# A change to a kernel

A Trainium2 kernel in raw Bass. Each change is traced through the code before it is run; then its result is given, and at the end why.

## The inputs

From the reference program:

~~~python
kernel_name = 'mk_adaln_ffn_d2_seqx_r4_59dd1c'
~~~

The reference program's inputs, by name, type and shape:

~~~text
x: float32 [8, 256, 512]
itok_Bx257_0_4111: int32 [8, 257]
itok_B_37_3939: int32 [8]
itok_B_0_6: int32 [8]
L0_cond_Wq: float32 [512, 512]
L0_cond_Wk: float32 [256, 512]
L0_cond_Wv: float32 [256, 512]
L0_cond_Wo: float32 [512, 512]
L0_cond_q_norm_scale: float32 [64]
L0_cond_k_norm_scale: float32 [64]
L0_cond_k_blocks: float32 [4112, 4, 16, 64]
L0_cond_v_blocks: float32 [4112, 4, 16, 64]
L0_ffn_gate_w: float32 [8, 512]
L0_ffn_W: float32 [512, 512]
L0_ffn_atoms: float32 [64, 4096]
L0_ffn_expert_atom_weights: float32 [8, 64]
L0_ffn_importance: float32 [8, 4096]
L0_ffn_mask_idx: int32 [4096]
L1_cond_W: float32 [512, 512]
L1_cond_A: float32 [8, 16, 512]
L1_cond_Bm: float32 [8, 512, 16]
L1_cond_scalings: float32 [8]
L1_ffn_gate_w: float32 [512, 8]
L1_ffn_fc1_w: float32 [8, 512, 512]
L1_ffn_fc1_b: float32 [8, 512]
L1_ffn_fc2_w: float32 [8, 512, 512]
L1_ffn_fc2_b: float32 [8, 512]
L1_ffn_alpha: float32 [8]
~~~

## The kernel

This version passes the check below. Parts that the changes do not touch are left out, as marked.

~~~python
import itertools
import numpy as np
import concourse.bass as bass
from concourse import mybir
from contextlib import ExitStack
F32 = mybir.dt.float32
BF16 = mybir.dt.bfloat16
I32 = mybir.dt.int32
ALU = mybir.AluOpType
ACT = mybir.ActivationFunctionType
AX = mybir.AxisListType.X
P = 128
NB, T, D = 8, 256, 512
N = NB * T
NT = N // P
KC = D // P
# ... lines 17 to 21 left out
NJ = 2 * WIN
NC = NJ // P
KW = WIN + P
# ... lines 25 to 27 left out
RMS_EPS = 1e-6
THETA = 10000.0
NE = 8
NS = 4096
# ... lines 32 to 37 stand in the diff
CELLS = D * D
MW = 3
DX = D + 4
DG = D + NE
# ... lines 42 to 45 left out
def words(region, off, dims, dt=F32, parts=P):
    n = int(np.prod(dims))
    a = region[0:parts, off:off + n]
    if dt != F32:
        a = a.bitcast(dt)
    if len(dims) == 1:
        return a
    names = "abcd"[:len(dims)]
    return a.rearrange(f"p ({' '.join(names)}) -> p {' '.join(names)}",
                       **{c: int(d) for c, d in zip(names[1:], dims[1:])})
def program(nc, d):
    ctx = ExitStack()
    with ctx:
        def sb(name, shape, dt=F32):
            return ctx.enter_context(nc.sbuf_tensor(name, shape, dt))
        def sem(name):
            return ctx.enter_context(nc.semaphore(name))
# ... lines 63 to 66 left out
        R3 = sb("R3", [P, NT * DX])
        R4 = sb("R4", [P, NT * DX])
# ... lines 69 to 77 left out
        mask_bc = words(R1, 12288, [NS], I32)
        table_bc = words(R3, 0, [BLK + NB * NBLK + 24], I32)
        hits = words(R3, 2112, [NC, 3, NB * SW])
        jrow_i = words(R3, 6500, [NJ], I32)
        win = words(R3, 7012, [NB, SB])
        eqk = words(R3, 7276, [NB, 9])
# ... lines 84 to 90 stand in the diff
        atoms = words(R4, KC * DG + 4096, [NS // 2])
        wkv = words(R2, 0, [KC, D])
        tabk_a = words(R2, 5888, [NT, HD])
        tabk_b = words(R2, 6912, [NT, HD])
# ... lines 95 to 99 left out
        xt = [words(region, base, [KC, 4 * P]) for region, base in ((R2, 10752), (R1, 8192), (R1, 10240))]
        kv_out = [words(R2, base, [D]) for base in (12800, 13312, 4096, 4608)]
# ... lines 102 to 104 left out
        sq = [words(R2, base, [KD]) for base in (14848, 15104, 5120, 5376)]
# ... lines 106 to 112 left out
        prob_t = [words(R2, base, [4, NJ // P - 1, P]) for base in (7424, 14336)]
        mask = words(R2, 8960, [2, KW])
        beyond = words(R2, 9728, [NJ])
        o_t = [words(R2, base, [KC, P]) for base in (10240, 15872)]
        stage = [words(R2, 10752 + 1024 * s, [1024]) for s in range(2)]
        w_o = words(R4, 0, [KC, DG])
        w0_t = words(R4, KC * DG, [KC, D])
        kv = [words(R4, KC * DG + 2048 + 2048 * s, [NC, D]) for s in range(2)]
        m_w = words(R1, 0, [KC, NE, D])
        a_rows = words(R3, 0, [NT, DX])
        xs_in = [words(R3, base, [DX]) for base in (0, DX, 2056, 2056 + DX)]
        xs_t = [words(R3, 1032 + 512 * s, [KC, P]) for s in range(2)]
        h_t = [words(R3, 2056 + 512 * s, [KC, P]) for s in range(2)]
        y_sb = [words(R3, 3088 + 512 * s, [D]) for s in range(2)]
        fc1_s = [words(R3, 4112 + 2048 * s, [KC, D]) for s in range(2)]
        yb = [words(R4, 512 * s, [D]) for s in range(2)]
        fc1 = words(R2, 0, [KC, NE, D])
        fc2 = words(R1, 0, [KC, NE, D])
        b2_bc = words(R4, 4096, [NE, D])
        x_row = [words(R3, 512 * s, [D]) for s in range(2)]
        y1 = [words(R3, 1024 + 512 * s, [D]) for s in range(2)]
        x1 = [words(R3, 3072 + 512 * s, [D]) for s in range(2)]
        x1_t = [words(R3, 4096 + 512 * s, [KC, P]) for s in range(2)]
        xa_t = [words(R3, 5120 + 128 * s, [P]) for s in range(2)]
        w1_t = words(R3, 5376, [KC, DG])
        lora_a = words(R3, 5376 + KC * DG, [KC, P])
        lora_b = sb("lora_b", [P, DG])
        zrow = sb("zrow", [P, DX])
        end_i = sb("end_i", [P, NE], I32)
        x2_rows = words(R4, 0, [NT, DX])
# ... lines 143 to 146 left out
        masks = sb("masks", [P, (KW + NJ) // 2])
        band = words(masks, 0, [KW // 2], BF16)
        jrow = words(masks, KW // 2, [NJ // 2], BF16)
# ... lines 150 to 152 left out
        lens_i = sb("lens_i", [P, NB], I32)
        ints = sb("ints", [P, 64], I32)
# ... lines 155 to 159 left out
        adapt_i = sb("adapt_i", [P, NB], I32)
# ... lines 161 to 163 left out
        iot = sb("iot", [P, 64], I32)
        iof = sb("iof", [P, 64])
# ... lines 166 to 178 left out
        old_idx = sb("old_idx", [P, 2 * NB], I32)
        new_idx = sb("new_idx", [P, NC * NB], I32)
        ms_i = sb("ms_i", [P, ST], I32)
        ms_f = sb("ms_f", [P, ST])
        cell_i = sb("cell_i", [P, ST], I32)
        cell_j = sb("cell_j", [P, ST], I32)
# ... lines 185 to 218 left out
        w_row = sb("w_row", [P, 2])
        tok_i = sb("tok_i", [P, 2], I32)
        selb16 = sb("selb16", [P, 2, NE], BF16)
        run = sb("run", [P, NE])
# ... lines 223 to 236 stand in the diff
            a = ps[:, b, :]
            if dims is None:
                return a
            n = int(np.prod(dims))
            a = ps[:, b, 0:n]
            if len(dims) == 1:
                return a
            return a.rearrange("p (a b) -> p a b", b=int(dims[-1]))
        S = {}
# ... lines 246 to 252 stand in the diff
                     "l_tx l_xt l_mm l_ye l_st k_in k_tx k_xt k_w k_m1 k_hg k_m2 k_ye k_yb k_st "
                     "c_in c_x1 c_tx c_xt c_xa c_xe c_h c_x2 c_g c_st").split():
            S2[name] = sem2(name)
# ... lines 256 to 264 left out
        NO, NF, NM, NL = (len(USES[k]) for k in ("open", "first", "mid", "last"))
        def uses(B):
            kind = "open" if B < 0 else "first" if B == 0 else "mid" if B < NB - 1 else "last" if B < NB else "after"
            base = 0 if B < 0 else NO if B == 0 else NO + NF + NM * (min(B, NB - 1) - 1) + (NL if B == NB else 0)
            return {x: base + n for n, x in enumerate(USES[kind])}
# ... lines 270 to 276 stand in the diff
                end = eng.value_load(end_i[0:1, e:e + 1], min_val=0, max_val=ROWS - P * NE)
                eng.dma_start(rows_d[bass.ds(end, P), :], zrow[:]).then_inc(S["zrows"], 16)
        @block.sync
        def _(sp):
# ... lines 281 to 310 left out
            xs_end = rows_d[NE * REGION:ROWS, :].rearrange("(p a) n -> p a n", p=P)
# ... lines 312 to 349 left out
            for b in range(NB):
# ... lines 351 to 357 left out
                for c in (b, b + 1) if b == 6 else (b,) if b < 6 else ():
                    sp.dma_start(a0[c], x0[c]).then_inc(S["acc_z"], 16)
                    sp.dma_start(a1[c], zero[:, 0:T // P * D]).then_inc(S["acc_z"], 16)
                if b in (1, 2):
                    e = 4 * (b - 1)
                    sp.dma_start(xs_end[:, e:e + 4, :], zero[:, 0:DX].unsqueeze(1).broadcast_to([P, 4, DX])).then_inc(S["zdone"], 16)
# ... lines 364 to 373 left out
            def rows_of(t, slots=BOTH):
                return [sp.value_load(row_i[0:1, bass.ds(t + s, 1)], min_val=0, max_val=ROWS - P) for s in slots]
            def fetch(row, b, load):
                sp.dma_start(xs_in[b], rows_d[bass.ds(row, P), :]).then_inc(load, 16)
            def rows0(i, b, slots=BOTH):
                rows = rows_of(2 * i + 4, slots)
                sp.wait_ge(S["l_mt"], i + 1)
                for s in slots:
                    sp.wait_ge(S2["l_tx"][s], i + 1)
                    fetch(rows[s], b + s, S4["l_in"][b + s])
            def rows1(i, slots=BOTH):
                rows = rows_of(2 * i + 2, slots)
                sp.wait_ge(S["k_mt"], i + 1)
# ... lines 387 to 400 stand in the diff
            rows0(PAIRS - 3, 2, LAST)
            acc_v = [d[f"acc{x}"].rearrange("(t p) n -> p t n", p=P) for x in range(2)]
            out_v = d["out"].rearrange("(t p) n -> p t n", p=P)
# ... lines 404 to 406 left out
            for s in range(2):
                sp.wait_ge(S2["l_st"][s], 16 * ((NTILE + 1 - s) // 2))
            for s in range(2):
                load_sums(s, s)
            def x_io(c0, c1):
                with sp.Fori(c0, c1) as i:
                    for s in range(2):
                        sp.wait_ge(S2["c_x1"][s], i + 1)
                        load_sums(2 * i + 2 + s, s)
                        sp.dma_start(out_v[:, 2 * i + s, :], x1[s]).then_inc(S2["c_st"][s], 16)
            x_io(0, NT // 2 - 1)
            for s in range(2):
                sp.wait_ge(S2["c_x1"][s], NT // 2)
# ... lines 420 to 441 stand in the diff
            po.memset(table_bc[:, BLK + NB * NBLK:], 0)
            po.drain()
            po.affine_select(out=ident[:], in_=ident[:], compare_op=ALU.not_equal, fill=1.0, base=0,
                             pattern=[[-1, P]], channel_multiplier=1)
# ... lines 446 to 453 left out
            po.affine_select(out=tri[:], in_=tri[:], compare_op=ALU.is_gt, fill=0.0, base=0,
                             pattern=[[1, P]], channel_multiplier=-1)
            po.affine_select(out=band[:], in_=band[:], compare_op=ALU.is_gt, fill=1.0, base=0,
                             pattern=[[1, KW]], channel_multiplier=-1)
            po.drain()
            po.affine_select(out=band[:], in_=band[:], compare_op=ALU.is_ge, fill=1.0, base=WIN,
                             pattern=[[-1, KW]], channel_multiplier=1)
# ... lines 461 to 463 left out
            def step(ins):
                n = next(root_steps)
                ins.then_inc(S["step"], 1)
                po.wait_ge(S["step"], n)
            def inverse_roots(src, out, k):
                x, y, t = nw_x[:, 0:k], nw_y[:, 0:k], nw_t[:, 0:k]
                step(po.tensor_scalar(x, src, 1.0 / HD, RMS_EPS, ALU.mult, ALU.add))
                step(po.tensor_scalar(y.bitcast(I32), x.bitcast(I32), -0.5, 1597463007.0, ALU.mult, ALU.add))
                for n in range(3):
                    step(po.tensor_tensor(t, y, y, ALU.mult))
                    step(po.tensor_tensor(t, t, x, ALU.mult))
                    step(po.tensor_scalar(t, t, -0.5, 1.5, ALU.mult, ALU.add))
                    if n < 2:
                        step(po.tensor_tensor(y, y, t, ALU.mult))
# ... lines 478 to 497 left out
            def scales(b):
                po.wait_ge(S["q_ss"], 2 * b + 2)
                step(inverse_roots(ssq[:], nw_y[:], 16))
# ... lines 501 to 535 left out
            for b in range(1, NB):
# ... lines 537 to 554 left out
                for n in range(4):
                    if b >= 2:
                        if n == 0:
                            po.wait_ge(S["r_slot"], b - 1)
                        send(a_rows, 2 * b - 4 + n // 2, n % 2, S["xs_sc"])
# ... lines 560 to 562 left out
            for b in (NB - 2, NB - 1):
                po.wait_ge(S["r_slot"], b + 1)
                for t in (2 * b, 2 * b + 1):
                    if t == NT - 1:
                        po.wait_ge(S["e_row"], 2)
                    for c in range(2):
                        send(a_rows, t, c, S["xs_sc"])
            def accumulate(sums, made, stored):
                for t in range(NTILE):
# ... lines 572 to 581 left out
            po.wait_ge(S["acc_z"], 32 * NB)
            accumulate((d["acc0"], d["acc1"]), S2["l_ye"], S2["l_st"])
            for b in range(NB):
                if b == NB - 2:
                    po.dma_start(b1_rows, d["b1"].rearrange("(r p) -> r p", p=P)).then_inc(S["b1_d"], 16)
                for s in range(2):
                    po.wait_ge(S2["c_x2"][s], b + 1)
                po.wait_ge(S["r_slot"], NB + b + 1)
# ... lines 590 to 592 left out
            for s in range(2):
                po.wait_ge(S2["c_st"][s], 16 * (NT // 2))
            accumulate((d["out"], d["out"]), S2["k_ye"], S2["k_st"])
            for s in range(2):
                po.wait_ge(S2["k_st"][s], 16 * ((NTILE + 1 - s) // 2))
        @block.tensor
        def _(pe):
# ... lines 600 to 633 left out
            def dots(B, j, s):
                wait(pe, S["s_mx"], 16 * B + 2 * j - 2)
                for u in (2 * j, 2 * j + 1):
                    qt, h = u // NH, HEADS[u % NH]
                    g = h // 2
                    base, p, jj = 64 * (g % 2), g // 2, (g // 2) * 2 + h % 2
                    pe.matmul(ps[:, 2 + u % 4, 0:KW], q_t[s][base:base + 64, jj, qt * P:(qt + 1) * P],
                              k_t[s][base:base + 64, p, qt * P:qt * P + KW], start=True, stop=True).then_inc(S["s_dot"], 1)
# ... lines 642 to 682 left out
            def count(at, n):
                wait(pe, S["r_sel"], n)
# ... lines 685 to 772 left out
            pe.wait_ge(S["r_ok"], 1)
# ... lines 774 to 782 left out
            def layer0(h, odd, now, after):
                i = 2 * h + odd
                es = [pe.value_load(ex_i[0:1, bass.ds(2 * i + s, 1)], min_val=0, max_val=NE - 1) for s in now]
                for s in now:
                    pe.wait_ge(S2["l_xt"][s], i + 1)
                    wait(pe, S2["l_ye"][s], i)
                    chunks(ps[:, 2 + s, :], lambda k: xs_t[s][:, k, :], lambda k: m_w[:, k, es[s], :]
                           ).then_inc(S2["l_mm"][s], 1)
                    if s in after:
# ... lines 792 to 798 stand in the diff
            layer0(PAIRS // 2 - 1, 1, LAST, ())
            pe.wait_ge(S["w5"], 48)
            pe.wait_ge(S["w1_ok"], 1)
# ... lines 802 to 805 left out
            def count1(n, more=True):
                wait(pe, S["r_sel"], NB + n)
# ... lines 808 to 810 left out
                pe.matmul(ps[:, 3, P + 2 * NE:P + 4 * NE], ones[:], sel, start=True, stop=True).then_inc(S["c_rt"], 1)
            def linear(i, first, more):
                for s in range(2):
                    pe.wait_ge(S2["c_xt"][s], i + 1)
                    wait(pe, S2["c_xe"][s], i)
                    if s == 1 and not first:
                        wait(pe, S["c_rtc"], i - 1)
                    chunks(ps[:, 2 + s, 0:P], lambda k: lora_a[:, k, :], lambda k: x1_t[s][:, k, :]).then_inc(S2["c_xa"][s], 1)
                for s in range(2):
# ... lines 820 to 825 left out
                    chunks(ps[:, 6 + s, 0:DG - D // 2], lambda k: x1_t[s][:, k, :], lambda k: w1_t[:, k, D // 2:DG], last=False)
                    pe.matmul(ps[:, 6 + s, 0:DG - D // 2], xa_t[s], lora_b[:, D // 2:DG], start=False, stop=True
# ... lines 828 to 833 left out
            with pe.Fori(1, NT // 2 - 1) as i:
# ... lines 835 to 837 left out
            pe.wait_ge(S["b1_d"], 16)
            pe.wait_ge(S2["c_x2"][0], NT // 2)
            pe.transpose(ps[:, 4, 0:NE * KC], b1_rows, ident[0:NE * KC, 0:NE * KC]).then_inc(S["b1_p"], 1)
            pe.wait_ge(S["r_ok"], 2)
            pe.wait_ge(S["fc1_d"], 32 * KC)
            pe.wait_ge(S["fc2_d"], 32 * KC)
            def layer1(i, now, after):
                es = [pe.value_load(ex_i[0:1, bass.ds(2 * i + s, 1)], min_val=0, max_val=NE - 1) for s in now]
                for s in now:
                    pe.wait_ge(S2["k_xt"][s], i + 1)
                    pe.wait_ge(S2["k_w"][s], i + 1)
                    wait(pe, S2["k_hg"][s], i)
                    for c in range(KC):
                        m = chunks(ps[:, 2 + s, c * P:(c + 1) * P], lambda k: fc1_s[s][:, k, c * P:(c + 1) * P],
                                   lambda k: xs_t[s][:, k, :])
                    m.then_inc(S2["k_m1"][s], 1)
                for s in after:
                    turn_x2(i + 1, s)
                for s in now:
                    pe.wait_ge(S2["k_hg"][s], i + 1)
                    wait(pe, S2["k_yb"][s], i)
                    chunks(ps[:, 6 + s, :], lambda k: h_t[s][:, k, :], lambda k: fc2[:, k, es[s], :]
# ... lines 860 to 866 stand in the diff
        @block.scalar
        def _(ac):
            chunked = "(k p) n -> p k n"
# ... lines 870 to 904 left out
            def copy_bank(b, dst):
                return ac.activation(dst, ps[:, b, :] if len(dst.shape) == 2 else ps[:, b, :].rearrange("p (a b) -> p a b", b=P),
# ... lines 907 to 972 left out
            ac.activation(w_o[:, :, D:DG], ps[:, 1, 0:KC * NE].rearrange("p (a b) -> p a b", b=NE), ACT.Copy)
            ac.activation(w1_g[:].rearrange("p a b -> p (a b)"), ps[:, 1, 64:64 + KC * NE], ACT.Copy)
            ac.activation(eaw_t[:], ps[:, 1, 192:192 + NE], ACT.Copy)
            ac.activation(lora_b[:, D:DG], ps[:, 1, 128:128 + NE], ACT.Copy).then_inc(S["pre_c"], 1)
# ... lines 977 to 982 left out
            evac(NB - 1, 15)
            o_out(NB - 1, 1, uses(NB - 1)["h1"] + 1)
            ac.wait_ge(S["e_lg"], 1)
# ... lines 986 to 992 stand in the diff
            fc1_v = d["fc1"].rearrange("e (k p) n -> p k e n", p=P)
            def load_fc(dst, src, m, signal):
                k, e = m // 2, slice(NE // 2 * (m % 2), NE // 2 * (m % 2 + 1))
                ac.dma_start(dst[:, k, e], src[:, k, e]).then_inc(signal, 16)
            def layer0(i, slots=BOTH):
                for s in slots:
                    ac.wait_ge(S2["l_tx"][s], i + 1)
                    wait(ac, S2["l_mm"][s], i)
                    ac.activation(xs_t[s].rearrange(flat), ps[:, s, :], ACT.Copy).then_inc(S2["l_xt"][s], 1)
                ac.wait_ge(S["l_f"], i + 1)
                ac.activation(ew[:], ew_in[:], ACT.Exp).then_inc(S["l_ex"], 1)
# ... lines 1004 to 1009 stand in the diff
                    ac.dma_start(lora_a, d["a_t"].rearrange(chunked, p=P)).then_inc(S["w5"], 16)
                    ac.dma_start(lora_b[:, 0:D], d["b_t"]).then_inc(S["w5"], 16)
            with ac.Fori(2 * KC, PAIRS - 1) as i:
                layer0(i)
            layer0(PAIRS - 1, LAST)
            for s in range(2):
                ac.wait_ge(S2["l_st"][s], 16 * ((NTILE + 1 - s) // 2))
# ... lines 1017 to 1021 left out
            def x2_out(i, s):
# ... lines 1023 to 1026 left out
                if s == 0:
                    ac.wait_ge(S["r_sel"], NB + i)
                ac.activation(lg[:, s, :], ps[:, 6 + s, D // 2:DG - D // 2], ACT.Copy).then_inc(S2["c_x2"][s], 1)
            def soft(i):
                ac.wait_ge(S["r_l"], i + 1)
                ac.activation(ew[:, 0, :], diff[:], ACT.Exp).then_inc(S["r_lexp"], 1)
# ... lines 1033 to 1042 left out
            for i in range(KC):
                outs(i)
                load_fc(fc2, fc2_v, 2 * i, S["fc2_d"])
                load_fc(fc2, fc2_v, 2 * i + 1, S["fc2_d"])
            with ac.Fori(KC, NT // 2 - 1) as i:
# ... lines 1048 to 1054 stand in the diff
            ac.activation(b1_t.rearrange(flat), ps[:, 4, 0:NE * KC], ACT.Copy)
            ac.drain()
            ac.wait_ge(S["r_ok"], 2)
            ac.wait_ge(S["fc1_d"], 32 * KC)
            def weights(i, s):
                e = ac.value_load(ex_i[0:1, bass.ds(2 * i + s, 1)], min_val=0, max_val=NE - 1)
                wait(ac, S2["k_m1"][s], i)
                ac.activation(fc1_s[s], fc1[:, :, e, :], ACT.Copy).then_inc(S2["k_w"][s], 1)
            def gelu(i, now, after):
                for s in now:
                    e = ac.value_load(ex_i[0:1, bass.ds(2 * i + s, 1)], min_val=0, max_val=NE - 1)
                    ac.wait_ge(S2["k_m1"][s], i + 1)
                    wait(ac, S2["k_m2"][s], i)
                    for c in range(KC):
                        g = ac.activation(h_t[s][:, c, :], ps[:, 2 + s, c * P:(c + 1) * P], ACT.Gelu, bias=b1_t[:, e, c:c + 1])
                    g.then_inc(S2["k_hg"][s], 1)
                    if s in after:
# ... lines 1072 to 1078 stand in the diff
        @block.vector
        def _(ve):
            TT, TS, CP = ve.tensor_tensor, ve.tensor_scalar, ve.tensor_copy
            def red(out, in_, op=ALU.max):
                return ve.tensor_reduce(out, in_, AX, op)
            ve.wait_ge(S["rope_d"], 16 * 2)
            ve.wait_ge(S["consts"], 1)
            CP(iof[:, 0:33], iot[:, 0:33])
            CP(lens[:], lens_i[:])
            ve.drain()
            CP(part[:, 0:1], iof[:, 32:33])
            ve.drain()
            for h in range(2):
                TS(pos[:, h:NT:2], lens[:], part[:, 0:1], float(P * h), ALU.add, ALU.add)
            ve.drain()
            TT(ang, pos[:].unsqueeze(2).broadcast_to([P, NT, HD // 2]), inv_f[:].unsqueeze(1).broadcast_to([P, NT, HD // 2]), ALU.mult)
            ve.drain()
            TS(ang2, ang, float(np.float32(1 / (2 * np.pi))), 12582912.0, ALU.mult, ALU.add)
            ve.drain()
            TS(ang2, ang2, 12582912.0, None, ALU.subtract)
            ve.drain()
            c1 = 6.28125
            c2 = float(np.float32(int((2 * np.pi - c1) * 2 ** 20) / 2 ** 20))
            c3 = float(np.float32(2 * np.pi - c1 - c2))
# ... lines 1103 to 1111 left out
            TS(ang2, ang2, float(np.float32(np.pi / 2)), None, ALU.add).then_inc(S["rope_in"], 1)
            TS(mark_w[:, 0:1], part[:, 0:1], 1.25, -1.25 * (P - 1) / 2, ALU.mult, ALU.add).then_inc(S["mark_in"], 1)
            ve.wait_ge(S["p0_dma"], 16 * 5)
            CP(tile_io[:], tile_ii)
            CP(jrow[:], jrow_i)
# ... lines 1117 to 1120 left out
            CP(ms_f[:], ms_i[:])
# ... lines 1122 to 1124 left out
            CP(first[:], ints[:, 0:8])
            TS(neg_len[:], lens[:], -1.0, None, ALU.mult)
            TS(room[:], lens[:], -1.0, float(SEQ), ALU.mult, ALU.add)
            CP(lo[:], ints[:, 8:16])
            CP(part[:, 1:3], ints[:, 16:18])
            TS(rev[:], iof[:, 0:NE], -1.0, float(NE), ALU.mult, ALU.add)
            TT(cell_i[:], cell_i[:], cell_j[:], ALU.bitwise_or)
            red(eaw_s[:, 2:3], eaw[:, 0:64])
# ... lines 1133 to 1139 left out
            def tables(w, a, b):
                for h in range(2):
                    TT(a[:, :, h * hh:(h + 1) * hh], cos_t, gains[:, w, h * hh:(h + 1) * hh].unsqueeze(1).broadcast_to([P, NT, hh]), ALU.mult)
                TT(b[:, :, 0:hh], sin_t, gains[:, w, hh:HD].unsqueeze(1).broadcast_to([P, NT, hh]), ALU.mult)
                TT(b[:, :, hh:HD], sin_t, gains[:, w, 0:hh].unsqueeze(1).broadcast_to([P, NT, hh]), ALU.mult)
# ... lines 1145 to 1155 left out
            def index_work():
                ve.wait_ge(S["table_d"], 16)
                for b in range(NB):
                    s0 = ve.value_load(ints[0:1, b:b + 1], min_val=0, max_val=(SEQ - WIN + P) // BLK + 8)
                    CP(win[:, b, :], table_bc[:, bass.ds(s0 + b * NBLK, SB)])
                TS(eqk[:, 0, 0:NE], iof[:, 0:NE], part[:, 1:2], None, ALU.is_equal)
                ve.drain()
                TT(eqk[:, 1, 0:NE], eqk[:, 0, 0:NE], scal_bc[:], ALU.mult)
                CP(sel_b[:], adapt_i[:])
                ve.drain()
                red(part[:, 3:4], eqk[:, 1, 0:NE], ALU.add)
# ... lines 1167 to 1169 left out
                TS(carry[:], lo[:], part[:, 2:3], float(BLK), ALU.add, ALU.is_ge)
                TS(off[:], lo[:], part[:, 2:3], None, ALU.add)
                ve.drain()
                ve.scalar_tensor_tensor(off[:], carry[:], -float(BLK), off[:], ALU.mult, ALU.add)
                TS(carry[:], carry[:], part[:, 1:2], None, ALU.add)
                ve.drain()
                TT(eqk, iof[:, 0:9].unsqueeze(1).broadcast_to([P, NB, 9]), carry[:].unsqueeze(2).broadcast_to([P, NB, 9]), ALU.is_equal)
                ve.drain()
                for c in range(NC):
                    TT(tmp9, eqk, win[:, :, 8 * c:8 * c + 9], ALU.mult)
                    ve.drain()
                    red(blk[:, c, :], tmp9, ALU.add)
                    ve.drain()
                yield
                TT(wr_tok, iof[:, 0:SW].unsqueeze(1).broadcast_to([P, NB, SW]), first[:].unsqueeze(2).broadcast_to([P, NB, SW]), ALU.add)
                ve.drain()
                TS(wr_tok, wr_tok, float(NBLK), None, ALU.is_lt)
# ... lines 1187 to 1192 left out
                TS(wr_tok, iof[:, 0:SW].unsqueeze(1).broadcast_to([P, NB, SW]), float(BLK), float(BLK), ALU.mult, ALU.add)
                ve.drain()
                TT(wr_tok, wr_tok, lo[:].unsqueeze(2).broadcast_to([P, NB, SW]), ALU.subtract)
                TS(ntf[0][:], iof[:, 0:NB], float(T), None, ALU.mult)
                ve.drain()
                TT(wr_tok, wr_tok, ntf[0][:].unsqueeze(2).broadcast_to([P, NB, SW]), ALU.add)
                TT(edge[:, 0], off[:].unsqueeze(2).broadcast_to([P, NB, NB]), lo[:].unsqueeze(1).broadcast_to([P, NB, NB]), ALU.is_ge)
# ... lines 1200 to 1202 left out
                TS(fidx[:, 0:2], blk[:, 0:2], float(BLK), None, ALU.mult)
                ve.drain()
                TT(fidx[:, 0:2], fidx[:, 0:2], off[:].unsqueeze(1).broadcast_to([P, 2, NB]), ALU.add)
                ve.drain()
                CP(old_idx[:], fidx[:, 0:2].rearrange("p c b -> p (c b)"))
# ... lines 1208 to 1305 left out
            def move_cells():
                CP(cell_f[:], cell_i[:])
                ve.drain()
                TS(ms_f[:], cell_f[:], -1.0, float(CELLS), ALU.mult, ALU.add)
# ... lines 1310 to 1316 left out
                CP(cell_i[:], cell_f[:])
# ... lines 1318 to 1347 left out
            def row_high(at, x, t, half):
                wait(ve, bk, at[x] + 1)
                CP(a_rows[:, t, D // 2:D], ps[:, 0, 0:D // 2])
                TS(lg[:, half, :], ps[:, 0, D // 2:DG - D // 2], 50.0, -50.0, ALU.min, ALU.max).then_inc(bc, 1)
            def add_cells():
                for m in range(16):
                    k, r = KC - 1 - m // 4, P * (m % 4)
                    for q in range(2):
                        if q == 0:
                            if m == 12:
                                ve.wait_ge(S["acc_z"], 32 * NB)
# ... lines 1359 to 1361 left out
                        add = TT(m_w[:, k, e, r:r + P], stage[m % 2].rearrange("p (r e) -> p e r", e=NE)[:, e],
                                 w0_t[:, k, r:r + P].unsqueeze(1).broadcast_to([P, 4, P]), ALU.add)
# ... lines 1364 to 1366 left out
            def b3(a):
                return a.unsqueeze(2).broadcast_to([P, 2, NE])
            def rb(a):
                return a.unsqueeze(1).broadcast_to([P, 2, NE])
            def choose(layer):
                ve.drain()
                src = lg
                for c in range(2):
                    oh = chosen_e[:, c]
                    red(best2[:, c, :], src[:])
                    ve.drain()
                    if c == 1:
                        gap = TT(diff[:], best2[:, 1, :], best2[:, 0, :], ALU.subtract)
                        if layer == 1:
                            gap.then_inc(S["r_l"], 1)
# ... lines 1382 to 1384 left out
                    red(rr[:, c, :], t1[:])
# ... lines 1386 to 1394 left out
                TT(selb16[:], chosen_e[:, 0], chosen_e[:, 1], ALU.add).then_inc(S["r_sel"], 1)
                yield
                if layer == 1:
                    TT(t3.rearrange("p c t e -> p (c t) e"), chosen_e[:].rearrange("p c t e -> p (c t) e"),
                       alpha_bc[:].unsqueeze(1).broadcast_to([P, 4, NE]), ALU.mult)
                    ve.drain()
                    red(al[:].rearrange("p c t -> p (c t)"), t3.rearrange("p c t e -> p (c t) e"), ALU.add)
                    ve.drain()
            def place(rows, t, layer, pre, tot_b, done):
                ve.drain()
                TT(t1[:], pre.rearrange("p (t e) -> p t e", e=NE), rb(run[:]), ALU.add)
                CP(t2[:], tot_b.rearrange("p (t e) -> p t e", e=NE)).then_inc(*done)
                ve.drain()
                TT(t1[:, 1, :], t1[:, 1, :], t2[:, 0, :], ALU.add)
                TT(run[:], run[:], t2[:, 0, :], ALU.add)
                if layer == 1:
                    TS(rs2[:], ew[:, 0, :], 1.0, None, ALU.add)
                ve.drain()
                TT(run[:], run[:], t2[:, 1, :], ALU.add)
                if layer == 1:
# ... lines 1415 to 1417 left out
                TT(t3, chosen_e[:], t1[:].unsqueeze(1).broadcast_to([P, 2, 2, NE]), ALU.mult)
                if layer == 1:
                    TT(best2[:, 1, :], best2[:, 0, :], ew[:, 0, :], ALU.mult)
                ve.drain()
                red(slot_f[:].rearrange("p c t -> p (c t)"), t3.rearrange("p c t e -> p (c t) e"), ALU.add)
                ve.drain()
                CP(slot_i[:, :, bass.ds(t, 2)], slot_f[:])
                CP(rows[:, bass.ds(t, 2), D + 3], rr[:, 0, :])
                if layer == 0:
                    CP(rows[:, bass.ds(t, 2), D + 1], diff[:])
                else:
                    TT(rows[:, bass.ds(t, 2), D + 1:D + 3].rearrange("p t c -> p c t"), best2[:], al[:], ALU.mult)
                ve.drain().then_inc(S["r_slot"], 1)
# ... lines 1431 to 1433 left out
                ve.memset(junk[:, 3:4], 0.0)
                return place(a_rows, t, 0, ps[:, 0, 0:2 * NE], ps[:, 0, 2 * NE:4 * NE], (bc, 1))
            def ends():
# ... lines 1437 to 1470 stand in the diff
                at = uses(B)
                for j in range(NH):
                    if j or not first:
# ... lines 1474 to 1500 left out
                    if j == 6 and B == 2:
                        ve.memset(ex_r, 0.0)
# ... lines 1503 to 1510 left out
                    if j == 7 and last:
                        wait(ve, bk, at["a2"] + 1)
                        CP(a_rows[:, 2 * B, 0:D // 2], ps[:, 0, 0:D // 2]).then_inc(bc, 1)
# ... lines 1514 to 1519 left out
            def mark(rows, r0, r1):
                TS(rows[:, r0:r1, D], iof[:, r0:r1], float(P), 1.0, ALU.mult, ALU.add)
# ... lines 1522 to 1526 left out
            TS(region0[:], iof[:, 0:NE], float(REGION), None, ALU.mult)
            TS(band[:], band[:], -BIG, None, ALU.mult)
            ve.drain()
            CP(run[:], region0[:])
# ... lines 1531 to 1547 left out
            ve.wait_ge(S["e_in"], 1)
            TS(lg[:, 1, :], ps[:, 2, D // 2:DG - D // 2], 50.0, -50.0, ALU.min, ALU.max).then_inc(S["e_lg"], 1)
            for _ in choose(0):
                pass
# ... lines 1552 to 1558 stand in the diff
            def take_meta(x, load, landed, slots, taken):
                for s in slots:
                    ve.wait_ge(load[s], landed)
                    CP(meta[:, s, :], x[s][:, D:DX])
                ve.drain().then_inc(taken, 1)
            def meta0(h, b, slots):
                take_meta(xs_in[b:b + 2], S4["l_in"][b:b + 2], 16 * h + 16, slots, S["l_mt"])
            def meta1(i, slots):
                take_meta(xs_in, S2["k_in"], 16 * i + 16, slots, S["k_mt"])
            def tokens(i, test):
                TS(tok_f[:], meta[:, :, 0], 0.0, float(4 * N), ALU.is_equal, ALU.mult)
                TT(rank[:], meta[:, :, 3], ex_r[:, bass.ds(2 * i, 2)], test)
                ve.drain()
                ve.scalar_tensor_tensor(tok_f[:], tok_f[:], -1.0, meta[:, :, 0], ALU.add, ALU.add)
            def layer0(h, odd, slots, after):
                i = 2 * h + odd
                tokens(i, ALU.not_equal)
                CP(ew_in[:, :, 0], meta[:, :, 1])
                TT(ew_in[:, :, 1], rank[:], meta[:, :, 1], ALU.mult)
                ve.drain().then_inc(S["l_f"], 1)
                if after:
                    meta0(h + odd, 2 - 2 * odd, after)
                ve.wait_ge(S["l_ex"], i + 1)
                TS(w_row[:], ew[:, :, 0], 1.0, None, ALU.add)
                ve.drain()
                ve.reciprocal(w_row[:], w_row[:])
                ve.drain()
                TT(w_row[:], w_row[:], ew[:, :, 1], ALU.mult)
                ve.drain()
                for s in slots:
                    wait(ve, S2["l_st"][s], 16 * i)
                    CP(tok_i[:, s:s + 1], tok_f[:, s:s + 1])
                    ve.wait_ge(S2["l_mm"][s], i + 1)
                    TS(y_sb[s], ps[:, 2 + s, :], w_row[:, s:s + 1], None, ALU.mult).then_inc(S2["l_ye"][s], 1)
                ve.drain()
            meta0(0, 0, BOTH)
            mark(x2_rows, 0, NT)
            with ve.Fori(0, PAIRS // 2 - 1) as h:
                layer0(h, 0, BOTH, BOTH)
                layer0(h, 1, BOTH, BOTH)
            layer0(PAIRS // 2 - 1, 0, BOTH, LAST)
            layer0(PAIRS // 2 - 1, 1, LAST, ())
            for s in range(2):
                ve.wait_ge(S2["l_st"][s], 16 * ((NTILE + 1 - s) // 2))
            def make_x1(i, s):
                ve.wait_ge(S2["c_in"][s], 32 * i + 32)
                ve.memset(junk[:, 8 + s:9 + s], 0.0)
                if not isinstance(i, int) or i > 0:
                    ve.wait_ge(S2["c_st"][s], 16 * i)
# ... lines 1608 to 1611 left out
            def place1(i):
                ve.wait_ge(S["c_rt"], i + 1)
                ve.memset(junk[:, 3:4], 0.0)
                ve.wait_ge(S["r_lexp"], i + 1)
                ve.memset(junk[:, 2:3], 0.0)
                return place(x2_rows, 2 * i, 1, ps[:, 3, P:P + 2 * NE], ps[:, 3, P + 2 * NE:P + 4 * NE], (S["c_rtc"], 1))
# ... lines 1618 to 1637 left out
            with ve.Fori(1, NT // 2 - 1) as i:
                linear(i, False, True)
            linear(NT // 2 - 1, False, False)
            routed(NT // 2 - 1)
# ... lines 1642 to 1650 stand in the diff
                    wait(ve, S2["k_m1"][s], i)
                    CP(xs_t[s].rearrange(flat), ps[:, s, :]).then_inc(S2["k_xt"][s], 1)
            def layer1(i, now, after):
                es = [ve.value_load(ex_i[0:1, bass.ds(2 * i + s, 1)], min_val=0, max_val=NE - 1) for s in now]
                tokens(i, ALU.is_equal)
                TT(w_row[:], rank[:], meta[:, :, 1], ALU.mult)
                TS(rank_w[:], rank[:], -1.0, 1.0, ALU.mult, ALU.add)
                ve.drain()
                TT(rank_w[:], rank_w[:], meta[:, :, 2], ALU.mult)
                ve.drain()
                TT(w_row[:], w_row[:], rank_w[:], ALU.add)
                ve.drain()
                if after:
                    meta1(i + 1, after)
                if after:
                    turned1(i + 1, after)
                if isinstance(i, int):
                    ve.wait_ge(S["b2_d"], 16)
                for s in now:
                    ve.wait_ge(S2["k_m2"][s], i + 1)
                    TT(yb[s], ps[:, 6 + s, :], b2_bc[:, es[s], :], ALU.add).then_inc(S2["k_yb"][s], 1)
                    ve.drain()
                    wait(ve, S2["k_st"][s], 16 * i)
                    CP(tok_i[:, s:s + 1], tok_f[:, s:s + 1])
                    TS(y_sb[s], yb[s], w_row[:, s:s + 1], None, ALU.mult)
                    ve.drain().then_inc(S2["k_ye"][s], 1)
            meta1(0, BOTH)
            turned1(0, BOTH)
            layer1(0, BOTH, BOTH)
            with ve.Fori(1, PAIRS - 2) as i:
                layer1(i, BOTH, BOTH)
            layer1(PAIRS - 2, BOTH, LAST)
            layer1(PAIRS - 1, LAST, ())
def kernel(**inputs):
# ... lines 1685 to 1726 left out
    for name, v in ins.items():
        v = t(v)
        arrays["in_" + name] = v
        d[name] = nc.dram_tensor("in_" + name, v.shape, mybir.dt.from_np(v.dtype), kind="ExternalInput").ap()
    for name, shape in (("new_kv", [N, D]), ("qn", [N, D]), ("m_buf", [CELLS + P, NE]), ("xs", [ROWS, D]),
                        ("meta0", [ROWS, MW]), ("meta1", [ROWS, MW]),
                        ("acc0", [N, D]), ("acc1", [N, D])):
        d[name] = nc.dram_tensor(name, shape, F32, kind="Internal").ap()
# ... lines 1735 to 1738 left out
~~~

## The check

Each version is built for the chip and then run in the instruction-level simulator with its race detector on. The run must end, and the outputs must be finite and agree with the reference within bounds. A version can fail by a data race, a semaphore race, a deadlock, NaN or inf, wrong values, a read of memory that it has not written, or a refusal by the build. The simulator fills memory that was never written with NaN and refuses most reads of bytes that still belong to an earlier tile. The race detector takes semaphore waits and drains, with what follows from them, as order. Queue order serves between TensorE's matmuls and transposes, except in the row-tile case below; on another engine it does not order a compute instruction's write after an earlier compute instruction's read, whatever the distance. It also counts as data races, when nothing orders them, two engines on one PSUM bank and 32-partition quadrant, reads included; two matmuls from different row tiles of one tiling mode into one bank and quadrant; and two Pool instructions in which different Q7 cores both read or both write the same 16 partitions, the cores being counted from each operand's start partition. A wait on an engine's compute instruction covers its earlier compute instructions. Most reads of SBUF or PSUM bytes last written under another tensor's name are refused, padding included.

## Change 1, to the kernel above

~~~diff
--- before.py
+++ after.py
@@ -32,6 +32,8 @@
 ST = NS // P
 NTILE = (2 * N + NE * (P - 1)) // P
 PAIRS = (NTILE + 1) // 2
+FULL = 24
+FP, REST = FULL // 2, NTILE - FULL
 BOTH, LAST = (0, 1), tuple(range(NTILE - 2 * (PAIRS - 1)))
 REGION = N + P
 ROWS = NE * REGION + NE * P
@@ -84,7 +86,7 @@
         tmp9 = words(R3, 7348, [NB, 9])
         wr_blk = words(R3, 7420, [NB, SW])
         wr_tok = words(R3, 7556, [NB, SW])
-        tile_ii = words(R3, 7700, [NTILE], I32)
+        tile_ii = words(R3, 7700, [REST], I32)
         raw_wo = words(R4, 0, [KC, D])
         raw_w1 = words(R4, 2048, [KC, D])
         raw_b = words(R3, 7740, [KC, P])
@@ -223,14 +225,18 @@
         region0 = sb("region0", [P, NE])
         nti = sb("nti", [P, NE], I32)
         ntf = [sb(f"ntf{i}", [P, NE]) for i in range(4)]
+        n_row, n_full, n_part, n_gap = (words(masks, FULL * NE + NE * k, [NE]) for k in range(4))
+        seg_end, seg_gap, seg_e = (words(masks, FULL * NE + 4 * NE + 2 * NE * k, [2 * NE]) for k in range(3))
         slot_f = sb("slot_f", [P, 2, 2])
         slot_i = sb("slot_i", [P, 2, NT], I32)
-        ex_c = words(masks, 0, [NTILE, NE])
-        ex_f = sb("ex_f", [P, NTILE])
+        ex_c = words(masks, 0, [FULL, NE])
+        ex_f = sb("ex_f", [P, FULL])
         ex_i = sb("ex_i", [P, NTILE], I32)
         ex_r = edge[:].rearrange("p a b c -> p (a b c)")[:, 0:2 * PAIRS]
         row_i = sb("row_i", [P, NTILE], I32)
-        tile_io = sb("tile_io", [P, NTILE])
+        tile_io = sb("tile_io", [P, REST])
+        rest_c = [words(region, base, [REST, 2 * NE]) for region, base in ((R4, KC * DG + 2048), (R3, 3088))]
+        rest_m = [words(region, base, [REST, 2 * NE]) for region, base in ((R4, KC * DG + 2304), (R3, 3344))]
         ps = ctx.enter_context(nc.psum_tensor("ps", [P, 8, 512], F32))
         rows_d = nc.dram_tensor("rows", [ROWS, DX], F32, kind="Internal").ap()
         def bank(b, dims=None):
@@ -246,7 +252,7 @@
         for name in ("rope_d gain_d p0_dma table_d imp_d mask_d atoms_d w_kv w_q raw_dma consts zero_ok rope_in rope_r idx_ok idx_n eaw_in imp_s eaw_ok mark_in mark_ok "
                      "delta wgt_ok eqa cell_ok pre_w pre_c b1_p zdone r_end zrows mscat bk bc e_in e_lg e_row "
                      "s_dot s_mx s_exp s_sc s_pt s_pe s_pv s_ot m_done att_w kv_mm kv_sq kv_nr rst step p1r p1o o_p1 o_k o_kc q_ss q_nw q_rp xq "
-                     "r_sel r_slot r_ok l_f l_ex l_mt k_mt r_l r_lexp acc_z xs_sc x2_sc w5 w1_ok b1_d b2_d fc1_d fc2_d c_rt c_rtc").split():
+                     "r_sel r_slot r_ok q_ok l_f l_ex l_mt k_mt r_l r_lexp acc_z xs_sc x2_sc w5 w1_ok b1_d b2_d fc1_d fc2_d c_rt c_rtc").split():
             S[name] = sem(name)
         S2 = {}
         for name in ("mstage kvd kvc "
@@ -270,7 +276,7 @@
         def periods(eng, period):
             for B in range(NB):
                 period(B, B % 2, 0 < B < NB - 1, B == 0, B == NB - 1)
-        block = ctx.enter_context(nc.Block())
+        block = ctx.enter_context(nc.Block(no_gpsimd_drain=True))
         def zero_ends(eng, n, experts):
             eng.wait_ge(S["r_end"], n)
             for e in experts:
@@ -387,14 +393,18 @@
                 for s in slots:
                     sp.wait_ge(S2["k_tx"][s], i + 1)
                     fetch(rows[s], s, S2["k_in"][s])
-            zero_ends(sp, 1, range(NE // 2))
             sp.wait_ge(S["r_ok"], 1)
             rows = rows_of(0, range(4))
-            sp.wait_ge(S["zrows"], 16 * NE)
             sp.wait_ge(S["xs_sc"], 32 * NT)
             for b in range(4):
                 fetch(rows[b], b, S4["l_in"][b])
-            with sp.Fori(0, PAIRS // 2 - 2) as h:
+            zero_ends(sp, 1, range(NE // 2))
+            with sp.Fori(0, FP // 2 - 1) as h:
+                rows0(2 * h, 0)
+                rows0(2 * h + 1, 2)
+            sp.wait_ge(S["q_ok"], 1)
+            sp.wait_ge(S["zrows"], 16 * NE)
+            with sp.Fori(FP // 2 - 1, PAIRS // 2 - 2) as h:
                 rows0(2 * h, 0)
                 rows0(2 * h + 1, 2)
             rows0(PAIRS - 4, 0)
@@ -420,22 +430,25 @@
                 sp.dma_start(out_v[:, NT - 2 + s, :], x1[s]).then_inc(S2["c_st"][s], 16)
             for s in range(2):
                 sp.wait_ge(S2["c_tx"][s], NT // 2)
-            zero_ends(sp, 2, range(NE // 2))
             sp.wait_ge(S["r_ok"], 2)
             rows = rows_of(0)
-            sp.wait_ge(S["zrows"], 32 * NE)
             sp.wait_ge(S["x2_sc"], 32 * NT)
             for s in BOTH:
                 fetch(rows[s], s, S2["k_in"][s])
             sp.dma_start(b2_bc, d["b2"].partition_broadcast(P)).then_inc(S["b2_d"], 16)
-            with sp.Fori(0, PAIRS - 2) as i:
+            zero_ends(sp, 2, range(NE // 2))
+            with sp.Fori(0, FP - 1) as i:
+                rows1(i)
+            sp.wait_ge(S["q_ok"], 2)
+            sp.wait_ge(S["zrows"], 32 * NE)
+            with sp.Fori(FP - 1, PAIRS - 2) as i:
                 rows1(i)
             rows1(PAIRS - 2, LAST)
         @block.gpsimd
         def _(po):
             po.iota(iot[:, 0:32], [[1, 32]], base=0, channel_multiplier=0)
             po.iota(iot[:, 32:33], [[0, 1]], base=0, channel_multiplier=1)
-            po.iota(tile_ii, [[1, NTILE]], base=0, channel_multiplier=0)
+            po.iota(tile_ii, [[1, REST]], base=FULL, channel_multiplier=0)
             po.iota(jrow_i, [[1, NJ]], base=-WIN, channel_multiplier=0)
             po.memset(ident[:], 0.0)
             po.memset(table_bc[:, 0:BLK], 0)
@@ -792,7 +805,11 @@
                         turn_x0(i + 1, h + odd, 2 - 2 * odd, s)
             for s in range(2):
                 turn_x0(0, 0, 0, s)
-            with pe.Fori(0, PAIRS // 2 - 1) as h:
+            with pe.Fori(0, FP // 2) as h:
+                layer0(h, 0, BOTH, BOTH)
+                layer0(h, 1, BOTH, BOTH)
+            pe.wait_ge(S["q_ok"], 1)
+            with pe.Fori(FP // 2, PAIRS // 2 - 1) as h:
                 layer0(h, 0, BOTH, BOTH)
                 layer0(h, 1, BOTH, BOTH)
             layer0(PAIRS // 2 - 1, 0, BOTH, LAST)
@@ -860,7 +877,10 @@
                            ).then_inc(S2["k_m2"][s], 1)
             for s in range(2):
                 turn_x2(0, s)
-            with pe.Fori(0, PAIRS - 2) as i:
+            with pe.Fori(0, FP) as i:
+                layer1(i, BOTH, BOTH)
+            pe.wait_ge(S["q_ok"], 2)
+            with pe.Fori(FP, PAIRS - 2) as i:
                 layer1(i, BOTH, BOTH)
             layer1(PAIRS - 2, BOTH, LAST)
             layer1(PAIRS - 1, LAST, ())
@@ -986,7 +1006,6 @@
             ac.activation(a_rows[:, NT - 1, D // 2:D], ps[:, 2, 0:D // 2], ACT.Copy).then_inc(S["e_row"], 1)
             ac.wait_ge(S["e_in"], 2)
             ac.activation(a_rows[:, NT - 1, 0:D // 2], ps[:, 3, 0:D // 2], ACT.Copy).then_inc(S["e_row"], 1)
-            zero_ends(ac, 1, range(NE // 2, NE))
             ac.wait_ge(S["xs_sc"], 32 * NT)
             ac.wait_ge(S["m_done"], 16)
             ac.wait_ge(S["r_ok"], 1)
@@ -1004,6 +1023,8 @@
             for i in range(2 * KC):
                 layer0(i)
                 load_fc(fc1, fc1_v, i, S["fc1_d"])
+                if i == 1:
+                    zero_ends(ac, 1, range(NE // 2, NE))
                 if i == 0:
                     ac.activation(w1_t[:, :, D:DG], w1_g[:], ACT.Copy).then_inc(S["w1_ok"], 1)
                     ac.dma_start(w1_t[:, :, 0:D], d["w1_t"].rearrange(chunked, p=P)).then_inc(S["w5"], 16)
@@ -1048,7 +1069,6 @@
                 outs(i)
             outs(NT // 2 - 1, False)
             soft(NT // 2 - 1)
-            zero_ends(ac, 2, range(NE // 2, NE))
             for s in range(2):
                 ac.wait_ge(S2["c_st"][s], 16 * (NT // 2))
             ac.wait_ge(S["b1_p"], 1)
@@ -1072,7 +1092,12 @@
                         weights(i + 1, s)
             for s in range(2):
                 weights(0, s)
-            with ac.Fori(0, PAIRS - 2) as i:
+            ac.wait_ge(S["x2_sc"], 32 * NT)
+            zero_ends(ac, 2, range(NE // 2, NE))
+            with ac.Fori(0, FP - 1) as i:
+                gelu(i, BOTH, BOTH)
+            ac.wait_ge(S["q_ok"], 2)
+            with ac.Fori(FP - 1, PAIRS - 2) as i:
                 gelu(i, BOTH, BOTH)
             gelu(PAIRS - 2, BOTH, LAST)
             gelu(PAIRS - 1, LAST, ())
@@ -1437,34 +1462,64 @@
                 ve.drain()
                 CP(end_i[:], run[:])
                 ve.drain().then_inc(S["r_end"], 1)
-            def tiles():
+            def tiles(layer):
                 def step(ins):
                     ve.drain()
                     return ins
-                ve.drain()
-                step(TT(ntf[0][:], run[:], region0[:], ALU.subtract))
-                step(TS(ntf[0][:], ntf[0][:], float(P - 1), None, ALU.add))
-                step(CP(nti[:], ntf[0][:]))
+                def ends_of(n, u, v):
+                    for sh in (1, 2, 4):
+                        TT(u[:, sh:], n[:, sh:], n[:, :NE - sh], ALU.add)
+                        step(CP(u[:, :sh], n[:, :sh]))
+                        n, u, v = u, v, u
+                    return n
+                ve.drain()
+                step(TT(n_row, run[:], region0[:], ALU.subtract))
+                step(CP(nti[:], n_row))
                 step(TS(nti[:], nti[:], 7, None, ALU.arith_shift_right))
-                CP(ntf[2][:], nti[:])
-                step(CP(ntf[0][:], nti[:]))
-                u, v = ntf[0], ntf[1]
-                for sh in (1, 2, 4):
-                    TT(v[:, sh:], u[:, sh:], u[:, :NE - sh], ALU.add)
-                    step(CP(v[:, :sh], u[:, :sh]))
-                    u, v = v, u
-                TS(ntf[3][:], ntf[2][:], -float(P), float(REGION), ALU.mult, ALU.add)
-                ve.drain()
-                step(TT(ex_c[:], u[:].unsqueeze(1).broadcast_to([P, NTILE, NE]),
-                        tile_io[:].unsqueeze(2).broadcast_to([P, NTILE, NE]), ALU.is_le))
+                step(CP(n_full, nti[:]))
+                u = ends_of(n_full, ntf[0], ntf[1])
+                step(TS(ntf[3][:], n_full, -float(P), float(REGION), ALU.mult, ALU.add))
+                step(TT(ex_c[:], u[:].unsqueeze(1).broadcast_to([P, FULL, NE]),
+                        iof[:, 0:FULL].unsqueeze(2).broadcast_to([P, FULL, NE]), ALU.is_le))
                 step(red(ex_f[:], ex_c[:, :, 0:NE - 1], ALU.add))
-                CP(ex_i[:], ex_f[:])
-                TS(ex_r[:, 0:NTILE], ex_f[:], -1.0, float(NE), ALU.mult, ALU.add)
-                step(TT(ex_c[:], ex_c[:], ntf[3][:].unsqueeze(1).broadcast_to([P, NTILE, NE]), ALU.mult))
+                CP(ex_i[:, 0:FULL], ex_f[:])
+                TS(ex_r[:, 0:FULL], ex_f[:], -1.0, float(NE), ALU.mult, ALU.add)
+                step(TT(ex_c[:], ex_c[:], ntf[3][:].unsqueeze(1).broadcast_to([P, FULL, NE]), ALU.mult))
                 step(red(ex_f[:], ex_c[:], ALU.add))
-                step(ve.scalar_tensor_tensor(ex_f[:], tile_io[:], float(P), ex_f[:], ALU.mult, ALU.add))
-                CP(row_i[:], ex_f[:])
+                step(ve.scalar_tensor_tensor(ex_f[:], iof[:, 0:FULL], float(P), ex_f[:], ALU.mult, ALU.add))
+                CP(row_i[:, 0:FULL], ex_f[:])
                 ve.drain().then_inc(S["r_ok"], 1)
+                CP(seg_end[:, 0:NE], u[:])
+                step(ve.scalar_tensor_tensor(n_row, n_full, -float(P), n_row, ALU.mult, ALU.add))
+                step(TS(n_part, n_row, 0.0, None, ALU.is_gt))
+                u = ends_of(n_part, ntf[0], ntf[1])
+                TS(seg_end[:, NE:2 * NE], u[:], seg_end[:, NE - 1:NE], None, ALU.add)
+                step(ve.scalar_tensor_tensor(n_gap, n_part, -float(P), ntf[3][:], ALU.mult, ALU.add))
+                CP(seg_gap[:, 0:NE - 1], ntf[3][:, 0:NE - 1])
+                step(ve.scalar_tensor_tensor(seg_gap[:, NE - 1:NE], n_full[:, 0:1], float(P), ntf[3][:, NE - 1:NE],
+                                             ALU.mult, ALU.add))
+                TS(seg_gap[:, NE - 1:NE], seg_gap[:, NE - 1:NE], -float(NE * REGION), None, ALU.add)
+                ve.scalar_tensor_tensor(seg_gap[:, NE:2 * NE - 1], n_full[:, 1:NE], float(P), n_gap[:, 0:NE - 1],
+                                        ALU.mult, ALU.add)
+                CP(seg_gap[:, 2 * NE - 1:2 * NE], n_gap[:, NE - 1:NE])
+                step(ve.memset(seg_e, 1.0))
+                ve.memset(seg_e[:, NE - 1:NE], 1.0 - NE)
+                step(ve.memset(seg_e[:, 2 * NE - 1:2 * NE], 0.0))
+                if layer == 1:
+                    for s in range(2):
+                        ve.wait_ge(S2["c_st"][s], 16 * (NT // 2))
+                c, w = rest_c[layer], rest_m[layer]
+                shape = [P, REST, 2 * NE]
+                step(TT(c, seg_end.unsqueeze(1).broadcast_to(shape), tile_io[:].unsqueeze(2).broadcast_to(shape), ALU.is_le))
+                step(TT(w, c, seg_e.unsqueeze(1).broadcast_to(shape), ALU.mult))
+                step(red(ex_f[:, 0:REST], w, ALU.add))
+                CP(ex_i[:, FULL:], ex_f[:, 0:REST])
+                TS(ex_r[:, FULL:NTILE], ex_f[:, 0:REST], -1.0, float(NE), ALU.mult, ALU.add)
+                step(TT(w, c, seg_gap.unsqueeze(1).broadcast_to(shape), ALU.mult))
+                step(red(ex_f[:, 0:REST], w, ALU.add))
+                step(ve.scalar_tensor_tensor(ex_f[:, 0:REST], tile_io[:], float(P), ex_f[:, 0:REST], ALU.mult, ALU.add))
+                CP(row_i[:, FULL:], ex_f[:, 0:REST])
+                ve.drain().then_inc(S["q_ok"], 1)
                 CP(run[:], region0[:])
             adds = add_cells()
             def period(B, s, mid, first, last):
@@ -1552,7 +1607,7 @@
             for _ in place0(at, NT - 2):
                 pass
             ends()
-            tiles()
+            tiles(0)
             for _ in adds:
                 pass
             ve.wait_ge(S["xs_sc"], 32 * NT)
@@ -1642,9 +1697,7 @@
             for _ in place1(NT // 2 - 1):
                 pass
             ends()
-            tiles()
-            for s in range(2):
-                ve.wait_ge(S2["c_st"][s], 16 * (NT // 2))
+            tiles(1)
             def turned1(i, slots):
                 for s in slots:
                     ve.wait_ge(S2["k_tx"][s], i + 1)
~~~

### Trace

1. Hunks in order.
 - Constants: FULL=24, FP=12, REST=NTILE-24.
 - `tile_ii` shrinks to [REST].
 - Views: new `n_*` and `seg_*` in `masks`; `ex_c` and `ex_f` sized to FULL; `tile_io` to REST; new `rest_c`, `rest_m` in R4 and R3.
 - New semaphore `q_ok`; `Block(no_gpsimd_drain=True)`.
 - SP layer 0: `zero_ends` and the `zrows` wait move after the first fetches; the loop is split at `q_ok`. SP layer 1: the same.
 - Pool: the iota runs over REST from base FULL.
 - PE: both loops are split at `q_ok`.
 - ACT: `zero_ends(ac, 1)` moves to i == 1 and `zero_ends(ac, 2)` after the first `weights`, behind an `x2_sc` wait; the gelu loop is split.
 - DVE: `tiles(layer)` is rewritten, and the `c_st` waits move inside it.

2. Sizes. N=2048, P=128, NE=8. NTILE=(4096+1016)//128=39, PAIRS=20, LAST=(0,), REST=15, FP//2=6, REGION=2176, ROWS=18432.
 Are the first 24 tiles always full? The remainders sum to at most 1016, and that sum must be a multiple of 128 since 4096 is, so it is at most 896. Full tiles are then at least 25. Tiles 0..23 never touch a tail.

3. Space. `prob_t` has NJ // P - 1 blocks and the WIN line is left out; WIN=256 fits `fidx[:, 0:2]` and the shapes. `masks` is then 448 words. The new views end at 192+32+48=272, below the old `ex_c` end of 39*8=312, so no byte of `masks` is newly overwritten. `ex_f` holds 24, and the REST uses need 15. `iof[:, 0:FULL]` lies inside the 32 iota columns that `CP(iof[:, 0:33], iot[:, 0:33])` fills.

4. Prefix sums. `ends_of(n, ntf[0], ntf[1])`: sh=1 writes ntf0, then n=ntf0, u=ntf1, v=ntf0. sh=2 writes ntf1, then u=ntf0. sh=4 writes ntf0, which is returned. No trip writes its own source. The TT and CP of a trip write disjoint columns, and the drain in `step` comes after its argument was issued, so each result is drained before use.

5. First half values. nf = count>>7. `ntf[3]`=2176-128*nf. For tile t<24, `ex_c` counts experts whose cumulative nf is <= t. Its e=7 entry is 0, because the total is at least 25. Row = 128t + sum over earlier experts of (2176-128nf) = 2176e + 128(t-cum). That is correct.

6. Second half values. The gaps of segments 0..7 sum to 8*2176 - 128F + 128*nf0 - 17408 = 128*nf0 - 128F. At t=F the row is 128*nf0, the tail tile of expert 0.
 Segment 8+k adds 128*nf[k+1] + 2176 - 128*nf[k] - 128*part[k], so the sum becomes 2176(k+1)+128*nf[k+1]-128F-128*cumpart: the start of the next tail. An expert with part=0 gives an empty segment whose gap still applies.
 After segment 15 the row is 17408 + 128(t-F-parts). F+parts is at least 32, so the largest excess is 6 tiles, inside the eight of `xs_end`.

7. Expert ids. `seg_e` is 1 except column 7 = 1-8 = -7 and column 15 = 0. Through full experts the sum runs 0..7, at segment 7's end it falls to 0, then it rises again to 7 and stays there. No id exceeds NE-1, so the `value_load` bounds hold.

8. Drains in the tail of `tiles`. `CP(seg_end[:, 0:NE], u[:])` reads ntf0. The next instruction is a drained step, and another drained step precedes the second `ends_of`. `TS(seg_end[:, NE:2 * NE], ...)` reads column 7 as a scalar, drained, and writes other columns. `seg_gap[:, 7]` is written by a drained step before the in-place TS. `n_gap` is drained before its readers. The whole-`seg_e` memset is drained before the two single-column memsets, and the later one is drained before use. `w` is overwritten only after the drained `red`. `ex_f` is overwritten only after `ve.drain().then_inc(S["r_ok"], 1)` and, the second time, after the drained TT. No pair stays open.

9. Do readers reach entries 24 and up too early?
 - SP layer 0: `rows0(i)` loads 2i+4; h=0..4 gives i<=9, entries 22,23. h=5 starts at 24, after `q_ok`.
 - PE layer 0: h<=5 gives i<=11, entries 22,23.
 - SP layer 1: `rows1` loads 2i+2, i<=10 gives 22,23.
 - PE layer 1: i<=11 gives 23.
 - ACT: `gelu(i)` also calls `weights(i + 1)`; i<=10 gives 22,23, and i=11 comes after the wait.
 Each boundary fits. Values 1 and 2 of `q_ok` come from DVE only. DVE's concurrent writes go to columns 24..38, apart from the columns read.

10. Tail zeros now run beside fetches. A zero write covers [end, end+128) with end >= 2176e+128*nf, and every early fetch stays below 2176e+128*nf. SP waits `zrows` 128, then 256, before fetching tile 24. All eight DMAs of a layer must be complete to reach those totals, since layer 1's begin after `r_end` 2, so no other increments can meet the first. `xs_sc` and `x2_sc` still precede all fetches. Layer 0's zeros are complete before layer 1's scatters, because SP's layer 0 waited for them.

11. Deadlock? SP at i=10 needs ACT's zeros, issued after ACT `layer0(1)`, which needs only pairs 0 and 1, already fetched. In layer 1 ACT waits `x2_sc` 512; Pool's scatters need `c_x2` and `r_slot`, both made earlier. DVE's `c_st` wait of 128 in `tiles(1)` needs SP's last x1 stores, gated by `c_x1` and issued before SP waits `r_ok` 2. No cycle.

12. `rest_c[0]` and `rest_m[0]` are R4 4128..4368 and 4384..4624, inside kv[0] (4128..6176), the even batches' buffer. Batch 7 uses kv[1]. DVE has seen `e_in` and PE work of batch 7, and a wait on PE covers its earlier reads. The pending `add_cells` reads `w0_t`, 2080..4128, which ends where rest_c begins. The kv load lines are left out.

13. `rest_c[1]`, `rest_m[1]` are R3 3088..3328 and 3344..3584, inside x1[0] (3072..3584). Its store DMA reads those bytes; the moved `ve.wait_ge(S2["c_st"][s], 16 * (NT // 2))` stands before the first write. PE's transposes of x1 precede the routing DVE has consumed. SP's early fetches land in 0..1032, `xs_t` in 1032..2056, `h_t` in 2056..3080, `fc1_s` from 4112: none touches 3088..3584. `y_sb[0]` reuses them on DVE after drains.

14. Without the Block's Pool drain, Pool still ends with waits on `k_st` for all its output DMAs. Accumulation takes tiles in a new order, yet each tile still holds one expert, so tokens within it stay distinct; the ordering lines in `accumulate` are left out. Semaphores stay below the 256 on the core, of which some are reserved, as far as printed.

15. Weighing: arithmetic, index boundaries and drains all close. The riskiest new access is the layer 1 scratch over x1[0], closed by the `c_st` waits inside `tiles(1)`; next are early fetches beside tail zeros, closed by the 25-full-tile bound. Residual doubt lies in unseen kv and accumulate lines. The forecast is a pass.

Verdict before the run: it passes the check (chance of passing: 83 in 100).

### Result

The version passed the check. It also gave the right result on a Trainium2 chip.

## Why change 1 passed

A near version failed with a data race:

~~~text
RaceCondition: Single-core race (core 0)
WRITE(R3) without proper synchronization with prior op WRITE(R3) that updates k_in_0 to 16, but this WRITE only waited on k_in_0 >= 0. The prior op is SDMA packets on HWDGE queue of SP (qSPDynamicHW) engines 0,1,2,3,4,5,6,7,8,9,10,11,12,13,14,15 (#191 on engine 0).
Prior Instruction I-651 :  SP DMACopy out=[dt.float32@R3_set:[[8256, 128], [1, 516]], R64[SP_bcreg0_lo:SP_bcreg0_hi]] in=[dt.float32@rows_set:R[SP_tmp_649][[516, 128], [1, 516]], R64[SP_bcreg0_lo:SP_bcreg0_hi]] queue=qSPDynamicHW mode=Copy oob_is_err=True cce_op=AluOpType.bypass single_packet=False ant_dge_precooked=True  update:S[k_in_0]+=16
[cut]
~~~

From that version to this one:

~~~diff
--- before.py
+++ after.py
@@ -236,6 +236,6 @@
         row_i = sb("row_i", [P, NTILE], I32)
         tile_io = sb("tile_io", [P, REST])
-        rest_c = [words(region, base, [REST, 2 * NE]) for region, base in ((R4, KC * DG + 2048), (R3, 0))]
-        rest_m = [words(region, base, [REST, 2 * NE]) for region, base in ((R4, KC * DG + 2304), (R3, 256))]
+        rest_c = [words(region, base, [REST, 2 * NE]) for region, base in ((R4, KC * DG + 2048), (R3, 3088))]
+        rest_m = [words(region, base, [REST, 2 * NE]) for region, base in ((R4, KC * DG + 2304), (R3, 3344))]
         ps = ctx.enter_context(nc.psum_tensor("ps", [P, 8, 512], F32))
         rows_d = nc.dram_tensor("rows", [ROWS, DX], F32, kind="Internal").ap()
@@ -1506,4 +1506,7 @@
                 ve.memset(seg_e[:, NE - 1:NE], 1.0 - NE)
                 step(ve.memset(seg_e[:, 2 * NE - 1:2 * NE], 0.0))
+                if layer == 1:
+                    for s in range(2):
+                        ve.wait_ge(S2["c_st"][s], 16 * (NT // 2))
                 c, w = rest_c[layer], rest_m[layer]
                 shape = [P, REST, 2 * NE]
@@ -1696,6 +1699,4 @@
             ends()
             tiles(1)
-            for s in range(2):
-                ve.wait_ge(S2["c_st"][s], 16 * (NT // 2))
             def turned1(i, slots):
                 for s in slots:
~~~

The early `r_ok` is the weak place. In `tiles(1)` it is published before the second half of the tables, so SP can fetch into `xs_in[0]` and `xs_in[1]`, R3 words 0 to 1032, while DVE still builds `rest_c[1]` and `rest_m[1]`.

The near version put those scratch views at R3 0 and 256, 240 words each. The message names a DMA on qSPDynamicHW that writes 516 words per partition of R3 and updates `k_in_0`: SP's first layer-1 `fetch` into `xs_in[0]`. The later write "only waited on k_in_0 >= 0". It is not named, but is likely DVE's `TT(c, ...)`, since DVE first waits on `k_in` in `meta1(0, BOTH)`, after `tiles(1)`.

This version uses 3088..3328 and 3344..3584. The fetch slots, `xs_t` (1032..2056) and `h_t` (2056..3080) end below them. They lie in `x1[0]` (3072..3584), which output DMAs read, so `ve.wait_ge(S2["c_st"][s], 16 * (NT // 2))` now precedes the first scratch write. The new place without the moved wait was not run.

The deciding rule, from the message and the stated check, is that a DMA's write on SP's queue and a later compute write that overlaps it need a semaphore wait that covers the DMA between them. The DMA page likewise gives the completion semaphore as the ordering for DMA data.

The trace in hindsight. Step 13 decided it: it lists what SP's early fetches cover, places the layer 1 scratch above them, and closes the `x1[0]` overlap with the moved `c_st` wait.

Step 3 inferred WIN=256 from shapes. Step 12 rested on left-out kv loads and step 14 on left-out lines of `accumulate`. The pass settles both doubts for the simulator and this test's inputs, and the chip result was right too.

To carry over. When a ready semaphore is moved ahead of part of the work it used to cover, list every buffer its waiters may now write and check that the remaining work's scratch avoids them, and that any wait guarding the scratch's new place comes before its first write.
